# Re-tiling the routed experts' down projection from two halves of 88 hidden rows to 112 + 64 rows, with the tail's high and low parts stacked in one operand

A Trainium2 kernel in raw Bass, reviewed for correctness before it was run.

## The reference

~~~python
import numpy as np
import jax
import jax.numpy as jnp
def _softmax(x, axis=-1):
    return jax.nn.softmax(x, axis=axis)
def _gelu(x):
    return jax.nn.gelu(x, approximate=True)
def _silu(x):
    return jax.nn.silu(x)
def _sigmoid(x):
    return jax.nn.sigmoid(x)
def _layernorm(x, axis=-1, eps=1e-05):
    m = jnp.mean(x, axis=axis, keepdims=True)
    v = jnp.var(x, axis=axis, keepdims=True)
    return (x - m) / jnp.sqrt(v + eps)
def _scatter_add(tgt, idx, src, axis=0):
    return tgt.at[idx].add(src)
def _segment_sum(src, seg, n):
    return jax.ops.segment_sum(src, seg, n)
kernel_name = 'mk_adaln_d1_jaxref_r8_ba6dca'
def setup_inputs(seed: int=0):
    np.random.seed(seed)
    _w = jnp.asarray
    def _L0_attn_setup():
        import jax, jax.numpy as jnp
        import numpy as np
        DIM = 256
        HIDDEN = 256
        HEADS = 4
        HD = HIDDEN // HEADS
        EPS = 1e-06
        BATCH = 4
        SEQ = 256
        key = jax.random.key(seed)
        k0, k1, k2, k3 = jax.random.split(key, 4)
        s = 0.02
        x = jax.random.normal(k0, (BATCH, SEQ, DIM), dtype=jnp.float32)
        W_in = jax.random.normal(k1, (HIDDEN, DIM), dtype=jnp.float32) * s
        W_gate = jax.random.normal(k2, (4 * HIDDEN, HIDDEN), dtype=jnp.float32) * s
        b_gate = jnp.zeros((4 * HIDDEN,), dtype=jnp.float32)
        rms_w = jnp.ones((HD,), dtype=jnp.float32)
        W_out = jax.random.normal(k3, (DIM, HIDDEN), dtype=jnp.float32) * s
        return {'x': x, 'W_in': W_in, 'W_gate': W_gate, 'b_gate': b_gate, 'rms_w': rms_w, 'W_out': W_out}
    _L0_attn_in = _L0_attn_setup()
    def _L0_ffn_setup():
        import jax, jax.numpy as jnp
        import numpy as np
        H, I, E, TOP_K = (256, 176, 16, 6)
        IS = 352
        NORM_TOPK_PROB = False
        def _silu_and_mul(gate_up):
            d = gate_up.shape[-1] // 2
            g, u = (gate_up[..., :d], gate_up[..., d:])
            return jax.nn.silu(g) * u
        key = jax.random.key(seed)
        ks = jax.random.split(key, 6)
        s = 0.02
        return {'x': jax.random.normal(ks[0], (1, 256, H), jnp.float32), 'gate_w': jax.random.normal(ks[1], (E, H), jnp.float32) * s, 'w1': jax.random.normal(ks[2], (E, 2 * I, H), jnp.float32) * s, 'w2': jax.random.normal(ks[3], (E, H, I), jnp.float32) * s, 'shared_w1': jax.random.normal(ks[4], (2 * IS, H), jnp.float32) * s, 'shared_w2': jax.random.normal(ks[5], (H, IS), jnp.float32) * s}
    _L0_ffn_in = _L0_ffn_setup()
    _L0_c = _w((lambda *s: np.random.randn(*s).astype(np.float32) * 0.05)(4, 256))
    _L0_wmod = _w((lambda *s: np.random.randn(*s).astype(np.float32) * 0.05)(256, 6 * 256) * 256 ** (-0.5))
    _d = {'L0_attn_x': _L0_attn_in['x'], 'L0_attn_W_in': _L0_attn_in['W_in'], 'L0_attn_W_gate': _L0_attn_in['W_gate'], 'L0_attn_b_gate': _L0_attn_in['b_gate'], 'L0_attn_rms_w': _L0_attn_in['rms_w'], 'L0_attn_W_out': _L0_attn_in['W_out'], 'L0_ffn_gate_w': _L0_ffn_in['gate_w'], 'L0_ffn_w1': _L0_ffn_in['w1'], 'L0_ffn_w2': _L0_ffn_in['w2'], 'L0_ffn_shared_w1': _L0_ffn_in['shared_w1'], 'L0_ffn_shared_w2': _L0_ffn_in['shared_w2'], 'L0_c': _L0_c, 'L0_wmod': _L0_wmod}
    _x0 = _d['L0_attn_x']
    _d['L0_attn_x'] = jax.random.normal(jax.random.fold_in(jax.random.key(seed), 1), (4, 512, 256), dtype=_x0.dtype)
    del _x0
    return _d
def reference(L0_attn_x, L0_attn_W_in, L0_attn_W_gate, L0_attn_b_gate, L0_attn_rms_w, L0_attn_W_out, L0_ffn_gate_w, L0_ffn_w1, L0_ffn_w2, L0_ffn_shared_w1, L0_ffn_shared_w2, L0_c, L0_wmod):
    def _L0_attn_ref(x, W_in, W_gate, b_gate, rms_w, W_out):
        import jax, jax.numpy as jnp
        import numpy as np
        DIM = 256
        HIDDEN = 256
        HEADS = 4
        HD = HIDDEN // HEADS
        EPS = 1e-06
        BATCH = 4
        SEQ = 256
        B, L, _ = x.shape
        xp = x @ W_in.T
        gates = xp @ W_gate.T + b_gate
        gates = gates.reshape(B, L, HEADS, 4 * HD).transpose(0, 2, 1, 3)
        i_g, f_g, o_g, c_t = jnp.split(gates, 4, axis=-1)
        i_g = jnp.exp(i_g)
        f_g = jax.nn.sigmoid(f_g)
        o_g = jax.nn.sigmoid(o_g)
        c_t = jnp.tanh(c_t)
        tm = lambda a: jnp.moveaxis(a, 2, 0)
        def step(c, g):
            i, f, o, cd = g
            c = f * c + i * cd
            c_norm = c * jax.lax.rsqrt(jnp.mean(c * c, axis=-1, keepdims=True) + EPS) * rms_w
            h = o * jnp.tanh(c_norm)
            return (c, h)
        c0 = jnp.zeros((B, HEADS, HD), dtype=x.dtype)
        _, hs = jax.lax.scan(step, c0, (tm(i_g), tm(f_g), tm(o_g), tm(c_t)))
        h_out = jnp.moveaxis(hs, 0, 1).reshape(B, L, HIDDEN)
        return h_out @ W_out.T
    def _L0_ffn_ref(x, gate_w, w1, w2, shared_w1, shared_w2):
        import jax, jax.numpy as jnp
        import numpy as np
        H, I, E, TOP_K = (256, 176, 16, 6)
        IS = 352
        NORM_TOPK_PROB = False
        def _silu_and_mul(gate_up):
            d = gate_up.shape[-1] // 2
            g, u = (gate_up[..., :d], gate_up[..., d:])
            return jax.nn.silu(g) * u
        B, S, Hd = x.shape
        xf = x.reshape(-1, Hd)
        T = xf.shape[0]
        shared_out = _silu_and_mul(xf @ shared_w1.T) @ shared_w2.T
        logits = xf @ gate_w.T
        probs = jax.nn.softmax(logits.astype(jnp.float32), axis=-1)
        routing_weights, selected = jax.lax.top_k(probs, TOP_K)
        if NORM_TOPK_PROB:
            routing_weights = routing_weights / routing_weights.sum(-1, keepdims=True)
        combine = jnp.zeros((T, E), jnp.float32).at[jnp.arange(T)[:, None], selected].add(routing_weights).astype(x.dtype)
        gate_up = jnp.einsum('th,eoh->teo', xf, w1)
        act = _silu_and_mul(gate_up)
        moe_out = jnp.einsum('te,tei,ehi->th', combine, act, w2)
        return (moe_out + shared_out).reshape(B, S, Hd)
    x = L0_attn_x
    mod = (_silu(L0_c) @ L0_wmod).reshape(L0_c.shape[0], 6, 1, -1)
    sa, ca, ga, sb, cb, gb = (mod[:, 0], mod[:, 1], mod[:, 2], mod[:, 3], mod[:, 4], mod[:, 5])
    ga = (2 * (ga >= 0) - 1) * jnp.maximum(jnp.abs(ga), 0.25)
    gb = (2 * (gb >= 0) - 1) * jnp.maximum(jnp.abs(gb), 0.25)
    h = _layernorm(x, axis=-1) * (1 + ca) + sa
    x = x + ga * _L0_attn_ref(h, L0_attn_W_in, L0_attn_W_gate, L0_attn_b_gate, L0_attn_rms_w, L0_attn_W_out)
    h = _layernorm(x, axis=-1) * (1 + cb) + sb
    x = x + gb * _L0_ffn_ref(h, L0_ffn_gate_w, L0_ffn_w1, L0_ffn_w2, L0_ffn_shared_w1, L0_ffn_shared_w2)
    return x
_drawn_inputs = setup_inputs
def setup_inputs(seed=0):
    import zlib
    import numpy as np
    out = dict(_drawn_inputs(seed))
    spreads = {'L0_attn_b_gate': (0.0, 0.321), 'L0_attn_rms_w': (1.0, 0.6)}
    factors = {'L0_attn_W_in': 4.051,
     'L0_attn_W_gate': 3.961,
     'L0_ffn_gate_w': 8.0,
     'L0_ffn_w1': 8.0,
     'L0_ffn_w2': 8.0,
     'L0_ffn_shared_w1': 8.0,
     'L0_ffn_shared_w2': 8.0}
    for name, (base, spread) in spreads.items():
        noise = np.random.default_rng([zlib.crc32(name.encode()), seed]).standard_normal(out[name].shape)
        drawn = base * np.exp(spread * noise) if base else spread * noise
        out[name] = jnp.asarray(drawn.astype(out[name].dtype))
    for name, factor in factors.items():
        out[name] = (out[name] * factor).astype(out[name].dtype)
    return out
~~~

## The kernel before

This version passed the check below.

Parts that the change does not touch are left out, as marked.

~~~python
from contextlib import ExitStack
import numpy as np
import concourse.bass as bass
from concourse import mybir
F32 = mybir.dt.float32
F32R = mybir.dt.float32r
I32 = mybir.dt.int32
BF16 = mybir.dt.bfloat16
ALU = mybir.AluOpType
ACT = mybir.ActivationFunctionType
AX = mybir.AxisListType
P = 128
BATCH, SEQ, DIM = 4, 512, 256
HEADS, HEAD_DIM = 4, 64
EXPERTS, EXPERT_HIDDEN, TOP_K = 16, 176, 6
SHARED_HIDDEN = 352
LN_EPS, RMS_EPS, GATE_FLOOR = 1e-5, 1e-6, 0.25
KT = DIM // P
TT = SEQ // P
GATE_C, GATE_I, GATE_F, GATE_O = range(4)
REFERENCE_GATES = (3, 0, 1, 2)
HEADS_PER_TILE = P // HEAD_DIM
SHARED_SLOTS = -(-SHARED_HIDDEN // P)
ROUTED_SLOTS = EXPERTS * EXPERT_HIDDEN // P
SLOTS = SHARED_SLOTS + ROUTED_SLOTS
UP_COLS = KT * 2 * P
SLOT_COLS = UP_COLS + DIM
SHIFT_A, SCALE_A, GAIN_A, SHIFT_B, SCALE_B, GAIN_B = range(6)
MODS = 6
MAX8 = 8
BIG_PROB = 2.0
RSQRT_SEED = float(0x5F3759DF)
RSQRT_STEPS = 11
SHARED_COUNT = BATCH * SHARED_SLOTS
NORMS = KT * TT * HEADS_PER_TILE
PADDED = EXPERTS + MAX8 - TOP_K
TOKENS = BATCH * SEQ
REGION = TOKENS + P
DUMMY_ROW = EXPERTS * REGION
XS_ROWS = DUMMY_ROW + P
ID_COL = DIM
PROB_COL = DIM + 1
ROW_COLS = DIM + 1 + PADDED + 1
BLOCKS = (TOKENS * TOP_K + EXPERTS * (P - 1)) // P
REG_GROUP = 12
BLK_RING = 6
ID_RING = 8
HIDDEN_RING = 3
Y_RING = 4
ACCS = 3
SUM_RING = 4
PAD_GROUPS = 4
HALF = EXPERT_HIDDEN // 2
EXPERT_UP = KT * 2 * EXPERT_HIDDEN
EXPERT_DOWN = 2 * DIM
UP_HI, UP_LO, DOWN_HI, DOWN_LO = 0, EXPERT_UP, 2 * EXPERT_UP, 2 * EXPERT_UP + EXPERT_DOWN
EXPERT_COLS = 2 * EXPERT_UP + 2 * EXPERT_DOWN
KEPT, ZONE_A, ZONE_B, ZONE_C = 4, 7, 9, 12
LATE_BLOCK = 4
WARM_UP = 12
def up_pieces():
    pieces = []
    for e in range(EXPERTS):
        at = 0
        while at < EXPERT_HIDDEN:
            row = e * EXPERT_HIDDEN + at
            n = min(EXPERT_HIDDEN - at, P - row % P)
            pieces.append((e, row // P, row % P, row % P + n, at))
            at += n
    return pieces
def down_pieces(e):
    pieces = []
    for half in range(2):
        at = 0
        while at < HALF:
            row = e * EXPERT_HIDDEN + half * HALF + at
            n = min(HALF - at, P - row % P)
            pieces.append((half, at, at + n, row // P, row % P))
            at += n
    return pieces
UP_PIECES = up_pieces()
def gates(a):
    return [("split", a, 0), ("input_gates", a, 0), ("gated_input", a, 0), ("other_gates", a, 0), ("recurrence", a, 0),
            ("input_gates", a, 1), ("gated_input", a, 1), ("other_gates", a, 1)]
def cycle(a):
    b = a - 1
    stages = [
        ("load_wide", a), ("split", a, 0), ("ids", b), ("normed", b, 1),
        ("input_gates", a, 0), ("gated_input", a, 0), ("other_gates", a, 0), ("turn", b, 1), ("split", b, 1),
        ("recurrence", a, 0), ("input_gates", a, 1), ("logits", b), ("gated_input", a, 1), ("other_gates", a, 1),
        ("softmax", b), ("rows", b), ("recurrence", a, 1), ("select", b), ("shared_up", b, 0),
        ("mean_squares", a), ("shared_act", b, 0), ("rank", b), ("scatter", b), ("shared_up", b, 1),
        ("scale_w_out", a), ("spread", a), ("turn_spread", a), ("shared_act", b, 1),
        ("shared_up", b, 2), ("cell_out", a), ("normed", a + 1, 0), ("project", a), ("shared_act", b, 2),
        ("turn", a + 1, 0), ("stats", a, 1),
        ("shared_down", b, 0), ("shared_down", b, 1), ("shared_down", b, 2), ("store_shared", b)]
    return [stage for stage in stages if 0 <= stage[1] < BATCH]
def schedule():
    order = [
# ... lines 100 to 119 left out
    after(("stats", 3, 1), *[("load_expert", e) for e in range(KEPT, ZONE_B)])
    after(("rows", 3), *[("load_expert", e) for e in range(ZONE_B, ZONE_C)])
    after(("rank", 3), ("table",), *[("split_expert", e) for e in range(KEPT, KEPT + 2)])
    after(("shared_act", 3, 1), *[("split_expert", e) for e in range(KEPT + 2, ZONE_A)])
    after(("shared_act", 3, 2), *[("split_expert", e) for e in range(ZONE_A, ZONE_C)])
    return order
def adaln_program(nc, x_in, w_in, w_gate_t, b_gate, rms_w, w_out_t, router_t, shared_w, routed_w,
                  cond_t, w_mod, out):
    ctx = ExitStack()
    with ctx:
        def sb(name, shape, dt=F32, home=ctx):
            return home.enter_context(nc.sbuf_tensor(name, shape, dt))
        def sem(name):
            return ctx.enter_context(nc.semaphore(name))
        def bank(name):
            return ctx.enter_context(nc.psum_tensor(name, [P, SEQ], F32))
        mods_dram = nc.dram_tensor("mods_dram", [BATCH, 2 * DIM], F32, kind="Internal").ap()
        xs = nc.dram_tensor("xs", [XS_ROWS, ROW_COLS], F32, kind="Internal").ap()
        accs = [nc.dram_tensor(f"acc{i}", [REGION, DIM], F32, kind="Internal").ap() for i in range(ACCS)]
# ... lines 139 to 196 left out
        with ExitStack() as home:
# ... lines 198 to 203 left out
            w_scaled = [sb(f"w_scaled{i}", [P, KT, DIM], F32, home) for i in range(2)]
            scratches.append(Scratch(1, home))
            shared_up_hi = sb("shared_up_hi", [P, SHARED_SLOTS, UP_COLS], F32R, home)
            shared_up_lo = sb("shared_up_lo", [P, SHARED_SLOTS, UP_COLS], F32R, home)
            shared_down_w = sb("shared_down_w", [P, SHARED_SLOTS, DIM], F32, home)
            hidden = [sb(f"hidden{i}", [P, SEQ], F32, home) for i in range(HIDDEN_RING)]
            shared_rows = sb("shared_rows", [P, TT, DIM], F32, home)
            payload.append(sb("payload1", [P, TT, ROW_COLS], F32, home))
            earlier = sb("earlier", [P, P], BF16, home)
            NORM_KINDS = (("in", F32), ("seed", I32), ("y", I32), ("t", F32))
# ... lines 214 to 223 left out
            exp_inv = sb("exp_inv", [P, TT], F32, home)
            best8 = sb("best8", [P, TT, MAX8], F32, home)
            taken = sb("taken", [P, TT, PADDED], F32, home)
            mask = [sb(f"mask{i}", [P, TT, EXPERTS], BF16, home) for i in range(2)]
            mask_sum = sb("mask_sum", [P, EXPERTS], F32, home)
            place = sb("place", [P, TT, EXPERTS], F32, home)
            place8 = sb("place8", [P, TT, MAX8], F32, home)
            place_at = [sb(f"place_at{i}", [P, TT, MAX8], I32, home) for i in range(2)]
        mod_rows = scratches[1].gate_o[0:BATCH, 0]
        gain_sign, gain_abs = (scratches[1].gate_f[0:BATCH, i] for i in range(2))
        with ExitStack() as home:
            acc_rows = [[sb(f"acc_rows{i}_{k}", [P, TT // 2, DIM], F32, home) for k in range(ACCS)]
                        for i in range(SUM_RING)]
        experts = sb("experts", [P, EXPERTS, EXPERT_COLS], F32R)
        y_rows = [sb(f"y_rows{i}", [P, DIM]) for i in range(Y_RING)]
        act_t_hi = [sb(f"act_t_hi{i}", [HALF, 2 * P], F32R) for i in range(2)]
        act_t_lo = [sb(f"act_t_lo{i}", [HALF, 2 * P], F32R) for i in range(2)]
        h_t_hi = [sb(f"h_t_hi{i}", [P, DIM], F32R) for i in range(2)]
        h_t_lo = [sb(f"h_t_lo{i}", [P, DIM], F32R) for i in range(2)]
        block_act = [sb(f"block_act{i}", [P, EXPERT_HIDDEN]) for i in range(2)]
        matched = [sb(f"matched{i}", [P, EXPERTS]) for i in range(2)]
        weight_of = [sb(f"weight_of{i}", [P, 1]) for i in range(2)]
        row_ids = [sb(f"row_ids{i}", [P, 1], I32) for i in range(ID_RING)]
        pre = [[bank(f"pre{i}_{k}") for k in range(2)] for i in range(2)]
        gate_ps, up_ps = bank("gate_ps"), bank("up_ps")
        route_ps = [bank(f"route_ps{i}") for i in range(2)]
        combined_ps = [gate_ps, up_ps]
        mod_ps = route_ps[1][:, 0:4 * KT * BATCH]
        mod_rows_ps = pre[1][0][0:BATCH, :]
        h_t_ps, act_t_ps, both_ps, y_ps = pre[0], pre[1], [gate_ps, up_ps], route_ps
        def logits_ps(b):
            return route_ps[b % 2][:, 0:TT * EXPERTS]
        def rank_ps(b):
            return route_ps[b % 2][:, TT * EXPERTS:2 * TT * EXPERTS]
        count_ps = route_ps[0][:, 2 * TT * EXPERTS:2 * TT * EXPERTS + EXPERTS]
        table_ps = route_ps[0][:, 2 * TT * EXPERTS + EXPERTS:2 * TT * EXPERTS + EXPERTS + 2 * (BLOCKS + 1)]
# ... lines 260 to 280 left out
        def pair(name):
            return [sem(f"{name}{p}") for p in range(2)]
        stats_done, aggr_done, ln_steps, neg_mean_done, normed_done, turned, full_done, hi_done, lo_done = (
            pair(n) for n in ("stats_done", "aggr_done", "ln_steps", "neg_mean_done", "normed_done", "turned",
# ... lines 285 to 305 left out
        h_t_mm, h_t_hi_done, h_t_lo_done, weight_done, id_done, both_mm, block_tanh, block_silu, block_act_done = (
            sem(n) for n in ("h_t_mm", "h_t_hi_done", "h_t_lo_done", "weight_done", "id_done", "both_mm", "block_tanh",
                             "block_silu", "block_act_done"))
        act_t_mm, act_t_hi_done, act_t_lo_done, y_mm, y_done = (sem(n) for n in (
            "act_t_mm", "act_t_hi_done", "act_t_lo_done", "y_mm", "y_done"))
        acc_sum0, acc_sum1, acc_scaled, out_ready = (sem(n) for n in (
            "acc_sum0", "acc_sum1", "acc_scaled", "out_ready"))
        MOD_STEPS, MOD_ROW_STEPS = 2, 6
        CONSTS = 11 + HEADS_PER_TILE
        CHUNKS = 2 * BATCH
        NORM_STEPS = 1 + RSQRT_STEPS
        SCATTERS = 16 * TT * TOP_K
        TABLE_STEPS = 14
        order = schedule()
        def up_part(e, at):
            return experts[:, e, at:at + EXPERT_UP]
        def down_part(e, at):
            return experts[0:HALF, e, at:at + EXPERT_DOWN]
        def up_raw(e):
            return expert_raw[e][:, UP_LO:UP_LO + EXPERT_UP]
        def down_raw(e):
            return expert_raw[e][0:HALF, DOWN_LO:DOWN_LO + EXPERT_DOWN]
        def pad_group(e):
            return e * PAD_GROUPS // EXPERTS
        def added_by(i):
            return 16 * (i // ACCS + 1)
        x_in_rows = x_in.rearrange("b (t p) d -> b p t d", p=P)
        out_rows = out.rearrange("b (t p) d -> b p t d", p=P)
        w_mod_rows = w_mod.rearrange("(k p) m -> p k m", p=P)
        w_gate_rows = w_gate_t.rearrange("(k p) m -> p k m", p=P)
        FIRST_MODS = (SCALE_A + 1) * DIM
        up_parts_of = {e: [piece[1:] for piece in UP_PIECES if piece[0] == e] for e in range(EXPERTS)}
        down_parts_of = {e: down_pieces(e) for e in range(EXPERTS)}
        def sync(e):
            def load_wide(b):
                if b >= 2:
                    e.wait_ge(w_scaled_done, b - 1)
# ... lines 343 to 366 left out
                    e.wait_ge(shared_up_mm, SHARED_SLOTS * (BATCH - 1))
                elif x == ZONE_A:
                    e.wait_ge(projected, 2 * BATCH)
                elif x == ZONE_B:
                    e.wait_ge(rows_mm, 2 * BATCH)
                    e.wait_ge(lo_done[1], KT * BATCH)
                    e.wait_ge(scattered[0], SCATTERS * BATCH // 2)
                elif x == ZONE_C:
                    e.wait_ge(shared_stored, 16 * BATCH)
            def load_expert(x):
                home_free(x)
                up = up_raw(x).rearrange("p (n c) -> p n c", n=2 * KT)
                for s, a, b, at in up_parts_of[x]:
                    e.dma_start(up[:, :, at:at + b - a], routed_w[:, s, 0:UP_COLS].rearrange(
                        "p (n c) -> p n c", n=2 * KT)[:, :, a:b]).then_inc(pair_in[x // 2], 16)
                for half, a, b, s, row in down_parts_of[x]:
                    e.dma_start(expert_raw[x][a:b, DOWN_LO + half * DIM:DOWN_LO + (half + 1) * DIM],
                                routed_w[row:row + b - a, s, UP_COLS:SLOT_COLS]).then_inc(pair_in[x // 2], 16)
            def table():
                e.wait_ge(table_steps, 1)
                regs = [e.alloc_register(f"pad_at{i}") for i in range(EXPERTS)]
                e.load(regs, pad_at[0:1, :])
                for x in range(EXPERTS):
                    at = e.snap(regs[x], min_val=0, max_val=DUMMY_ROW - P)
                    e.dma_start(xs[bass.ds(at, P), :], pad_rows[:, :]).then_inc(pads_in[pad_group(x)], 16)
            e.dma_start(x_rows[0][:, :, :], x_in_rows[0]).then_inc(x_loaded[0], 16)
            e.dma_start(w_in_raw[:, :, :], w_in.rearrange("(k p) m -> p k m", p=P)).then_inc(w_in_in, 16)
            e.dma_start(w_gate_raw[:, :, 0:SEQ], w_gate_rows[:, :, 0:SEQ]).then_inc(w_gate_in[0], 16)
            e.dma_start(w_mod_raw[:, :, 0:FIRST_MODS], w_mod_rows[:, :, 0:FIRST_MODS]).then_inc(first_mods_in, 16)
            e.dma_start(w_gate_raw[:, :, SEQ:2 * SEQ], w_gate_rows[:, :, SEQ:2 * SEQ]).then_inc(w_gate_in[1], 16)
            e.dma_start(gate_bias[:, :], b_gate).then_inc(small_in, 16)
            for h in range(HEADS_PER_TILE):
# ... lines 399 to 412 left out
            e.wait_ge(cleared, 16 * (ACCS + 1))
            regs = [[e.alloc_register(f"row{j}_{i}") for i in range(REG_GROUP)] for j in range(2)]
            for i in range(BLOCKS):
                if i % REG_GROUP == 0:
                    n = min(REG_GROUP, BLOCKS - i)
                    e.load(regs[i // REG_GROUP % 2][0:n], row_table[0:1, i:i + n])
                if i == 0:
# ... lines 420 to 427 left out
                row = e.snap(regs[i // REG_GROUP % 2][i % REG_GROUP], min_val=0, max_val=DUMMY_ROW)
                e.dma_start(blk[i % BLK_RING][:, :], xs[bass.ds(row, P), :]).then_inc(blk_in[i % BLK_RING], 16)
                if i == BLK_RING - 1:
                    for x in range(ZONE_C, EXPERTS):
# ... lines 432 to 440 left out
            for n in range(CHUNKS + SUM_RING):
                if n >= SUM_RING:
                    b, rows = (n - SUM_RING) // 2, slice((n - SUM_RING) % 2 * 2, (n - SUM_RING) % 2 * 2 + 2)
                    e.wait_ge(out_ready, n - SUM_RING + 1)
                    e.dma_start(out_rows[b][:, rows, :], x_rows[b][:, rows, :]).then_inc(out_stored, 16)
                if n < CHUNKS:
                    load_sums(n)
            e.wait_ge(out_stored, 16 * CHUNKS)
        def tensor(e):
            emptied = {}
            def wait_emptied(ps):
                if id(ps) in emptied:
                    e.wait_ge(*emptied[id(ps)])
            def split_products(dst, pairs, start=True, stop=True):
                n = 0
                for (a_hi, a_lo), (b_hi, b_lo) in pairs:
# ... lines 457 to 559 left out
            def logits(b):
# ... lines 561 to 569 left out
                m.then_inc(logits_mm, 1)
            def rows(b):
                w, banks = scratches[b % 2], pre[b % 2]
                for half in range(2):
# ... lines 574 to 581 left out
            def rank(b):
# ... lines 583 to 591 left out
                e.matmul(ps, ones[:, :], carry[:, b:b + 1, :].broadcast_to([P, TT, EXPERTS]),
                         start=False, stop=True).then_inc(rank_mm, 1)
                emptied[id(route_ps[b % 2])] = (place_done, b + 1)
            def shared_up(b, s):
# ... lines 596 to 600 left out
                for part, ps, done, emptier in ((0, gate_ps, shared_gate_mm, silu_done), (1, up_ps, shared_up_mm, act_done)):
                    wait_emptied(ps)
                    pairs = []
                    for k in range(KT):
                        cols = slice((2 * k + part) * P, (2 * k + part + 1) * P)
                        pairs.append(((shared_up_hi[:, s, cols], shared_up_lo[:, s, cols]),
                                      (w.hi[:, k, :], w.lo[:, k, :])))
                    split_products(ps[:, :], pairs).then_inc(done, 1)
                    emptied[id(ps)] = (emptier, n + 1)
            def shared_down(b, s):
# ... lines 611 to 624 left out
            def table():
                e.wait_ge(carried, BATCH)
                wait_emptied(route_ps[0])
                e.matmul(count_ps, ones[:, :], carry[:, BATCH, :], start=True, stop=True).then_inc(count_mm, 1)
                e.wait_ge(table_steps, TABLE_STEPS)
                for i in range(2):
# ... lines 631 to 635 left out
            stages = dict(warm_up=warm_up, combine_weights=combine_weights, mods=mods, mod_rows=make_mod_rows,
                          turn=turn, input_gates=input_gates, other_gates=other_gates, mean_squares=mean_squares,
                          turn_spread=turn_spread, project=project, logits=logits, rows=rows, rank=rank, shared_up=shared_up,
                          shared_down=shared_down, table=table)
            for stage, *at in order:
                if stage in stages:
                    stages[stage](*at)
            regs = [[e.alloc_register(f"owner{j}_{i}") for i in range(REG_GROUP)] for j in range(2)]
            owners = {}
            def turn_block(i):
                ps = h_t_ps[i % 2]
# ... lines 647 to 651 left out
                for k in range(KT):
                    m = e.transpose(ps[:, k * P:(k + 1) * P], blk[i % BLK_RING][:, k * P:(k + 1) * P], ident[:, :])
                m.then_inc(h_t_mm, 1)
            def up_block(i):
                ps, x = both_ps[i % 2], min(i, EXPERTS - 1)
                if i % REG_GROUP == 0:
                    n = min(REG_GROUP, BLOCKS - i)
                    if i == 0:
                        e.wait_ge(tables_made, 2)
                    e.load(regs[i // REG_GROUP % 2][0:n], owner_table[0:1, i:i + n])
                owners[i] = e.snap(regs[i // REG_GROUP % 2][i % REG_GROUP], min_val=0, max_val=EXPERTS - 1)
                if i < EXPERTS:
                    e.wait_ge(expert_up_lo, x + 1)
                if i < 2:
                    wait_emptied(ps)
                else:
                    e.wait_ge(block_act_done, i - 1)
                e.wait_ge(h_t_lo_done, i + 1)
                split_products(ps[:, 0:2 * EXPERT_HIDDEN], [
                    ((h_t_hi[i % 2][:, k * P:(k + 1) * P], h_t_lo[i % 2][:, k * P:(k + 1) * P]),
                     tuple(experts[:, bass.ds(owners[i], 1), at + k * 2 * EXPERT_HIDDEN:at + (k + 1) * 2 * EXPERT_HIDDEN]
                           for at in (UP_HI, UP_LO))) for k in range(KT)]).then_inc(both_mm, 1)
            def turn_act(i):
                ps = act_t_ps[i % 2]
                if i < 2:
                    wait_emptied(ps)
                else:
                    e.wait_ge(act_t_lo_done, i - 1)
                e.wait_ge(block_act_done, i + 1)
                for half in range(2):
                    m = e.transpose(ps[0:HALF, half * P:(half + 1) * P],
                                    block_act[i % 2][:, half * HALF:(half + 1) * HALF], ident[:, :])
                m.then_inc(act_t_mm, 1)
            def down_block(i):
                ps, x = y_ps[i % 2], min(i, EXPERTS - 1)
                if i < EXPERTS:
                    e.wait_ge(expert_down_lo, x + 1)
                if i < 2:
                    wait_emptied(ps)
                else:
                    e.wait_ge(y_done, i - 1)
                e.wait_ge(act_t_lo_done, i + 1)
                split_products(ps[:, 0:DIM], [
                    ((act_t_hi[i % 2][:, half * P:(half + 1) * P], act_t_lo[i % 2][:, half * P:(half + 1) * P]),
                     tuple(experts[0:HALF, bass.ds(owners[i], 1), at + half * DIM:at + (half + 1) * DIM]
                           for at in (DOWN_HI, DOWN_LO))) for half in range(2)]).then_inc(y_mm, 1)
            for i in range(BLOCKS + 3):
                if i < BLOCKS:
                    turn_block(i)
                if 0 <= i - 1 < BLOCKS:
                    up_block(i - 1)
                if 0 <= i - 2 < BLOCKS:
                    turn_act(i - 2)
                if i - 3 >= 0:
                    down_block(i - 3)
        def scalar(e):
            def combine_weights(half):
                cols = slice(half * SEQ, (half + 1) * SEQ)
                for k in range(KT):
                    e.wait_ge(combined, half * KT + k + 1)
                    e.copy(w_gates_hi[:, k, cols], combined_ps[k][:, :]).then_inc(gates_hi_done, 1)
            def normed(b, p):
                w = scratches[b % 2]
# ... lines 715 to 727 left out
            def turn(b, p):
# ... lines 729 to 737 left out
                for k in range(KT):
# ... lines 739 to 742 left out
                    e.activation(w.hi[:, k, :], banks[k][:, :], ACT.Identity, bias=shift,
                                 scale=scale).then_inc(hi_done[p], 1)
            def rows(b):
                if b >= 2:
                    e.wait_ge(scattered[b % 2], SCATTERS * (b // 2))
# ... lines 748 to 790 left out
            def split_shared(s):
                if s == 0:
                    e.wait_ge(shared_in, 32)
                e.copy(shared_up_hi[:, s, :], shared_raw[:, s, :]).then_inc(shared_hi_done, 1)
            def shared_act(b, s):
                n = b * SHARED_SLOTS + s
# ... lines 797 to 800 left out
            def store_shared(b):
# ... lines 802 to 804 left out
                for half in range(2):
                    e.copy(shared_rows[:, half * 2:half * 2 + 2, :].rearrange("p t d -> p (t d)"),
                           pre[(b + 1) % 2][half][:, :]).then_inc(shared_taken, 1)
                e.wait_ge(shared_taken, 2 * (b + 1))
                e.dma_start(accs[0][b * SEQ:(b + 1) * SEQ, :].rearrange("(t p) d -> p t d", p=P),
                            shared_rows[:, :, :]).then_inc(shared_stored, 16)
            def split_expert(x):
                e.wait_ge(pair_in[x // 2], 16 * sum(len(up_parts_of[y]) + len(down_parts_of[y]) for y in (x, x ^ 1)))
                e.copy(up_part(x, UP_HI), up_raw(x)).then_inc(expert_up_hi, 1)
                e.copy(down_part(x, DOWN_HI), down_raw(x)).then_inc(expert_down_hi, 1)
            e.dma_start(cond[:, :, :], cond_t.rearrange("(k p) b -> p k b", p=P)).then_inc(cond_in, 16)
            e.wait_ge(cond_in, 16)
            e.activation(cond_tanh[:, :, :], cond[:, :, :], ACT.Tanh, scale=0.5).then_inc(cond_tanh_done, 1)
            stages = dict(combine_weights=combine_weights, turn=turn, input_gates=input_gates,
                          normed=normed, other_gates=other_gates, recurrence=recurrence, cell_out=cell_out, rows=rows,
                          logits=logits, split_shared=split_shared, shared_act=shared_act, store_shared=store_shared,
                          split_expert=split_expert)
# ... lines 822 to 824 left out
            def split_block(i):
                e.wait_ge(h_t_mm, i + 1)
                if i >= 2:
                    e.wait_ge(both_mm, i - 1)
                e.copy(h_t_hi[i % 2][:, :], h_t_ps[i % 2][:, 0:DIM]).then_inc(h_t_hi_done, 1)
                if i >= ID_RING:
                    e.wait_ge(added[(i - ID_RING) % ACCS], added_by(i - ID_RING))
                e.wait_ge(blk_in[i % BLK_RING], 16 * (i // BLK_RING + 1))
                e.copy(row_ids[i % ID_RING][:, :], blk[i % BLK_RING][:, ID_COL:ID_COL + 1].bitcast(I32)).then_inc(
                    id_done, 1)
            def tanh_block(i):
                e.wait_ge(both_mm, i + 1)
                if i >= 2:
                    e.wait_ge(act_t_mm, i - 1)
                e.activation(block_act[i % 2][:, :], both_ps[i % 2][:, 0:EXPERT_HIDDEN], ACT.Tanh,
                             scale=0.5).then_inc(block_tanh, 1)
            def split_act(i):
                e.wait_ge(act_t_mm, i + 1)
                if i >= 2:
                    e.wait_ge(y_mm, i - 1)
                e.copy(act_t_hi[i % 2][:, :], act_t_ps[i % 2][0:HALF, 0:2 * P]).then_inc(act_t_hi_done, 1)
            def take_y(i):
                e.wait_ge(y_mm, i + 1)
                if i >= Y_RING:
                    e.wait_ge(added[(i - Y_RING) % ACCS], added_by(i - Y_RING))
                e.copy(y_rows[i % Y_RING][:, :], y_ps[i % 2][:, 0:DIM]).then_inc(y_done, 1)
            for i in range(BLOCKS + 3):
                if i < BLOCKS:
                    split_block(i)
                if 0 <= i - 1 < BLOCKS:
                    tanh_block(i - 1)
                if 0 <= i - 2 < BLOCKS:
                    split_act(i - 2)
                if i - 3 >= 0:
                    take_y(i - 3)
                x = ZONE_C + (i - LATE_BLOCK) // 2
                if i >= LATE_BLOCK and i % 2 == 0 and x < EXPERTS:
                    split_expert(x)
        def vector(e):
# ... lines 864 to 869 left out
            def start_between(steps):
                settle()
                between[0] = steps
            def rsqrt(value, seed, y, tmp, done, count):
                yf = y.bitcast(F32)
                e.wait_ge(done, count)
                e.tensor_scalar(seed, value.bitcast(I32), 1, None, ALU.logical_shift_right).then_inc(done, 1)
                yield
                e.wait_ge(done, count + 1)
                e.tensor_scalar(y, seed, -1.0, RSQRT_SEED, ALU.mult, ALU.add).then_inc(done, 1)
                yield
                for n in range(3):
                    at = count + 2 + 3 * n
                    e.wait_ge(done, at)
                    e.tensor_tensor(tmp, value, yf, ALU.mult).then_inc(done, 1)
# ... lines 885 to 923 left out
            def combine_weights(half):
                cols = slice(half * SEQ, (half + 1) * SEQ)
                for k in range(KT):
                    e.wait_ge(gates_hi_done, half * KT + k + 1)
                    e.tensor_tensor(w_gates_lo[:, k, cols], combined_ps[k][:, :], w_gates_hi[:, k, cols].bitcast(F32),
                                    ALU.subtract).then_inc(gates_lo_done, 1)
                    beat()
            def make_half_bias():
# ... lines 932 to 967 left out
            def split(b, p):
                w = scratches[b % 2]
                for k in range(KT):
                    e.wait_ge(hi_done[p], KT * b + k + 1)
                    e.tensor_tensor(w.lo[:, k, :], w.h_full[:, k, :], w.hi[:, k, :].bitcast(F32),
                                    ALU.subtract).then_inc(lo_done[p], 1)
                    beat()
            def gated_input(b, k):
# ... lines 976 to 1024 left out
            def project(b):
                for half in range(2):
                    rows = x_rows[b][:, half * 2:half * 2 + 2, :].rearrange("p t d -> p (t d)")
                    e.wait_ge(projected, 2 * b + half + 1)
                    e.tensor_tensor(rows, rows, pre[b % 2][half][:, :], ALU.add).then_inc(residual_done, 1)
                    beat()
            def by_expert(v):
                return v.rearrange("p (t o) -> p t o", o=1).broadcast_to([P, TT, EXPERTS])
            def logits(b):
                scores = logits_ps(b).rearrange("p (t x) -> p t x", x=EXPERTS)
                e.wait_ge(logits_mm, b + 1)
                e.tensor_reduce(neg_max[:, :], scores, AX.X, ALU.max, negate=True).then_inc(neg_max_done, 1)
                beat()
                e.wait_ge(neg_max_done, b + 1)
# ... lines 1039 to 1102 left out
            def split_shared(s):
                e.wait_ge(shared_hi_done, s + 1)
                e.tensor_tensor(shared_up_lo[:, s, :], shared_raw[:, s, :], shared_up_hi[:, s, :].bitcast(F32),
                                ALU.subtract).then_inc(shared_lo_done, 1)
                beat()
            def table():
# ... lines 1109 to 1111 left out
                e.tensor_scalar(pad_at[:, :], count_ps, -1.0, None, ALU.add).then_inc(done, 1)
                e.tensor_tensor(count_f[:, :], count_ps, region_ends[:, :], ALU.subtract).then_inc(done, 1)
                e.wait_ge(done, 2)
                e.tensor_scalar(count_i[:, :], count_f[:, :], P - 1.0, None, ALU.add).then_inc(done, 1)
# ... lines 1116 to 1133 left out
                e.scalar_tensor_tensor(out=block_row[:, :], in0=owner[:, :], scalar=float(REGION),
                                       in1=blocks_before[:, :], op0=ALU.mult, op1=ALU.add).then_inc(done, 1)
                e.tensor_scalar(block_owner[:, :], owner[:, :], EXPERTS - 1.0, None, ALU.min).then_inc(done, 1)
                e.wait_ge(done, 11)
                e.tensor_scalar(block_row[:, :], block_row[:, :], float(DUMMY_ROW), None, ALU.min).then_inc(done, 1)
                e.tensor_scalar(spread_table[:, 0, :], ident[:, 0:BLOCKS + 1], block_owner[:, 0:1], None,
                                ALU.mult).then_inc(done, 1)
# ... lines 1141 to 1147 left out
            def split_expert(x):
                e.wait_ge(expert_up_hi, x + 1)
                e.tensor_tensor(up_part(x, UP_LO), up_raw(x), up_part(x, UP_HI).bitcast(F32),
                                ALU.subtract).then_inc(expert_up_lo, 1)
                beat()
                e.wait_ge(expert_down_hi, x + 1)
                e.tensor_tensor(down_part(x, DOWN_LO), down_raw(x),
                                down_part(x, DOWN_HI).bitcast(F32), ALU.subtract).then_inc(expert_down_lo, 1)
                beat()
            e.wait_ge(cond_tanh_done, 1)
# ... lines 1158 to 1169 left out
            def split_block(i):
# ... lines 1171 to 1173 left out
                e.tensor_tensor(h_t_lo[i % 2][:, :], h_t_ps[i % 2][:, 0:DIM], h_t_hi[i % 2][:, :].bitcast(F32),
                                ALU.subtract).then_inc(h_t_lo_done, 1)
            def weigh_block(i):
                if i >= 2:
# ... lines 1178 to 1180 left out
                e.wait_ge(blk_in[i % BLK_RING], 16 * (i // BLK_RING + 1))
                e.scalar_tensor_tensor(out=matched[i % 2][:, :], in0=expert_ids[:, :], scalar=owner_wide[:, i:i + 1],
                                       in1=blk[i % BLK_RING][:, PROB_COL:PROB_COL + EXPERTS], op0=ALU.is_equal,
                                       op1=ALU.mult, accum_out=weight_of[i % 2][:, :]).then_inc(weight_done, 1)
            def act_block(i):
                buf, ps = block_act[i % 2], both_ps[i % 2]
                e.wait_ge(block_tanh, i + 1)
                e.scalar_tensor_tensor(out=buf[:, :], in0=buf[:, :], scalar=1.0, in1=ps[:, 0:EXPERT_HIDDEN],
                                       op0=ALU.add, op1=ALU.mult).then_inc(block_silu, 1)
                e.wait_ge(block_silu, i + 1)
                e.wait_ge(weight_done, i + 1)
                e.scalar_tensor_tensor(out=buf[:, :], in0=buf[:, :], scalar=weight_of[i % 2][:, 0:1],
                                       in1=ps[:, EXPERT_HIDDEN:2 * EXPERT_HIDDEN], op0=ALU.mult,
                                       op1=ALU.mult).then_inc(block_act_done, 1)
            def split_act(i):
                e.wait_ge(act_t_hi_done, i + 1)
                if i >= 2:
                    e.wait_ge(y_mm, i - 1)
                e.tensor_tensor(act_t_lo[i % 2][:, :], act_t_ps[i % 2][0:HALF, 0:2 * P],
                                act_t_hi[i % 2][:, :].bitcast(F32), ALU.subtract).then_inc(act_t_lo_done, 1)
            for i in range(BLOCKS + 2):
                if i < BLOCKS:
                    split_block(i)
                    weigh_block(i)
                if 0 <= i - 1 < BLOCKS:
                    act_block(i - 1)
                if i - 2 >= 0:
                    split_act(i - 2)
                x = ZONE_C + (i - LATE_BLOCK) // 2
                if i >= LATE_BLOCK and i % 2 == 0 and x < EXPERTS:
                    split_expert(x)
            e.wait_ge(gain_b_in, 16)
            for n in range(CHUNKS):
                b, rows = n // 2, slice(n % 2 * 2, n % 2 * 2 + 2)
                first, second, third = (v[:, :, :] for v in acc_rows[n % SUM_RING])
                e.wait_ge(acc_in[n % SUM_RING], 16 * ACCS * (n // SUM_RING + 1))
# ... lines 1217 to 1222 left out
                e.wait_ge(acc_scaled, n + 1)
                e.tensor_tensor(x_rows[b][:, rows, :], x_rows[b][:, rows, :], first, ALU.add).then_inc(out_ready, 1)
        def gpsimd(e):
            def ids(b):
# ... lines 1227 to 1230 left out
            def scatter(b):
# ... lines 1232 to 1234 left out
                for t in range(TT):
                    for n in range(TOP_K):
                        e.indirect_dma_start(xs, bass.IndirectOffsetOnAxis(ap=place_at[b % 2][:, t, n:n + 1], axis=0),
                                             payload[b % 2][:, t, :], None).then_inc(scattered[b % 2], 16)
            e.memset(ident[:, :], 0.0).then_inc(zeroed, 1)
            e.memset(zero, 0.0).then_inc(zeroed, 1)
            e.memset(head_mean[:, :], 0.0).then_inc(zeroed, 1)
# ... lines 1242 to 1258 left out
            e.iota(expert_ids[:, :], [[1, EXPERTS]], base=0, channel_multiplier=0,
                   allow_small_or_imprecise_dtypes=True).then_inc(consts_made, 1)
            e.iota(region_ends[:, :], [[REGION, EXPERTS]], base=1, channel_multiplier=0,
                   allow_small_or_imprecise_dtypes=True).then_inc(consts_made, 1)
            e.iota(block_ids[:, :], [[0, 1]], base=0, channel_multiplier=1,
                   allow_small_or_imprecise_dtypes=True).then_inc(consts_made, 1)
            e.memset(half_of[:, :], 0.5).then_inc(consts_made, 1)
            e.memset(ones_16[:, :], 1.0).then_inc(consts_made, 1)
# ... lines 1267 to 1287 left out
        block.gpsimd(gpsimd)
def slot_weights(gate, up, down):
    rows = gate.shape[0]
    slots = -(-rows // P)
# ... lines 1292 to 1301 left out
def kernel(**inputs):
# ... lines 1303 to 1325 left out
    args = [nc.dram_tensor(n, v.shape, mybir.dt.from_np(v.dtype), kind="ExternalInput").ap()
            for n, v in arrays.items()]
    args.append(nc.dram_tensor("out", (BATCH, SEQ, DIM), F32, kind="ExternalOutput").ap())
# ... lines 1329 to 1331 left out
~~~

## The change

The down projection of each routed block contracted 176 hidden rows as two halves of 88, with three float32r products per half, so six matmuls. The new split takes 112 rows as a main tile and 64 as a tail tile. The tail's high part sits on partitions 0–63 and its low part on 64–127, against a weight tile that holds the same 64 rows twice, so one full-height matmul gives two of the three products. This leaves five matmuls per block, and the low-part subtraction of the main tile can start as soon as its high part has been copied.

~~~diff
--- before.py
+++ after.py
@@ -49,9 +49,10 @@
 Y_RING = 4
 ACCS = 3
 SUM_RING = 4
 PAD_GROUPS = 4
-HALF = EXPERT_HIDDEN // 2
+TAIL = P // 2
+MAIN = EXPERT_HIDDEN - TAIL
 EXPERT_UP = KT * 2 * EXPERT_HIDDEN
 EXPERT_DOWN = 2 * DIM
 UP_HI, UP_LO, DOWN_HI, DOWN_LO = 0, EXPERT_UP, 2 * EXPERT_UP, 2 * EXPERT_UP + EXPERT_DOWN
 EXPERT_COLS = 2 * EXPERT_UP + 2 * EXPERT_DOWN
@@ -69,14 +70,14 @@
             at += n
     return pieces
 def down_pieces(e):
     pieces = []
-    for half in range(2):
+    for tile, to, start, count in ((0, 0, 0, P), (1, 0, MAIN, TAIL), (1, TAIL, MAIN, TAIL)):
         at = 0
-        while at < HALF:
-            row = e * EXPERT_HIDDEN + half * HALF + at
-            n = min(HALF - at, P - row % P)
-            pieces.append((half, at, at + n, row // P, row % P))
+        while at < count:
+            row = e * EXPERT_HIDDEN + start + at
+            n = min(count - at, P - row % P)
+            pieces.append((tile, to + at, to + at + n, row // P, row % P))
             at += n
     return pieces
 UP_PIECES = up_pieces()
 def gates(a):
@@ -235,10 +236,10 @@
             acc_rows = [[sb(f"acc_rows{i}_{k}", [P, TT // 2, DIM], F32, home) for k in range(ACCS)]
                         for i in range(SUM_RING)]
         experts = sb("experts", [P, EXPERTS, EXPERT_COLS], F32R)
         y_rows = [sb(f"y_rows{i}", [P, DIM]) for i in range(Y_RING)]
-        act_t_hi = [sb(f"act_t_hi{i}", [HALF, 2 * P], F32R) for i in range(2)]
-        act_t_lo = [sb(f"act_t_lo{i}", [HALF, 2 * P], F32R) for i in range(2)]
+        act_t = [sb(f"act_t{i}", [P, 2 * P], F32R) for i in range(2)]
+        act_t_lo = [sb(f"act_t_lo{i}", [MAIN, P], F32R) for i in range(2)]
         h_t_hi = [sb(f"h_t_hi{i}", [P, DIM], F32R) for i in range(2)]
         h_t_lo = [sb(f"h_t_lo{i}", [P, DIM], F32R) for i in range(2)]
         block_act = [sb(f"block_act{i}", [P, EXPERT_HIDDEN]) for i in range(2)]
         matched = [sb(f"matched{i}", [P, EXPERTS]) for i in range(2)]
@@ -319,13 +320,13 @@
         order = schedule()
         def up_part(e, at):
             return experts[:, e, at:at + EXPERT_UP]
         def down_part(e, at):
-            return experts[0:HALF, e, at:at + EXPERT_DOWN]
+            return experts[:, e, at:at + EXPERT_DOWN]
         def up_raw(e):
             return expert_raw[e][:, UP_LO:UP_LO + EXPERT_UP]
         def down_raw(e):
-            return expert_raw[e][0:HALF, DOWN_LO:DOWN_LO + EXPERT_DOWN]
+            return expert_raw[e][:, DOWN_LO:DOWN_LO + EXPERT_DOWN]
         def pad_group(e):
             return e * PAD_GROUPS // EXPERTS
         def added_by(i):
             return 16 * (i // ACCS + 1)
@@ -378,10 +379,10 @@
                 up = up_raw(x).rearrange("p (n c) -> p n c", n=2 * KT)
                 for s, a, b, at in up_parts_of[x]:
                     e.dma_start(up[:, :, at:at + b - a], routed_w[:, s, 0:UP_COLS].rearrange(
                         "p (n c) -> p n c", n=2 * KT)[:, :, a:b]).then_inc(pair_in[x // 2], 16)
-                for half, a, b, s, row in down_parts_of[x]:
-                    e.dma_start(expert_raw[x][a:b, DOWN_LO + half * DIM:DOWN_LO + (half + 1) * DIM],
+                for tile, a, b, s, row in down_parts_of[x]:
+                    e.dma_start(expert_raw[x][a:b, DOWN_LO + tile * DIM:DOWN_LO + (tile + 1) * DIM],
                                 routed_w[row:row + b - a, s, UP_COLS:SLOT_COLS]).then_inc(pair_in[x // 2], 16)
             def table():
                 e.wait_ge(table_steps, 1)
                 regs = [e.alloc_register(f"pad_at{i}") for i in range(EXPERTS)]
@@ -677,12 +678,10 @@
                     wait_emptied(ps)
                 else:
                     e.wait_ge(act_t_lo_done, i - 1)
                 e.wait_ge(block_act_done, i + 1)
-                for half in range(2):
-                    m = e.transpose(ps[0:HALF, half * P:(half + 1) * P],
-                                    block_act[i % 2][:, half * HALF:(half + 1) * HALF], ident[:, :])
-                m.then_inc(act_t_mm, 1)
+                e.transpose(ps[:, 0:P], block_act[i % 2][:, 0:P], ident[:, :])
+                e.transpose(ps[0:TAIL, P:2 * P], block_act[i % 2][:, MAIN:EXPERT_HIDDEN], ident[:, :]).then_inc(act_t_mm, 1)
             def down_block(i):
                 ps, x = y_ps[i % 2], min(i, EXPERTS - 1)
                 if i < EXPERTS:
                     e.wait_ge(expert_down_lo, x + 1)
@@ -690,12 +689,16 @@
                     wait_emptied(ps)
                 else:
                     e.wait_ge(y_done, i - 1)
                 e.wait_ge(act_t_lo_done, i + 1)
-                split_products(ps[:, 0:DIM], [
-                    ((act_t_hi[i % 2][:, half * P:(half + 1) * P], act_t_lo[i % 2][:, half * P:(half + 1) * P]),
-                     tuple(experts[0:HALF, bass.ds(owners[i], 1), at + half * DIM:at + (half + 1) * DIM]
-                           for at in (DOWN_HI, DOWN_LO))) for half in range(2)]).then_inc(y_mm, 1)
+                main, main_lo, tail = act_t[i % 2][0:MAIN, 0:P], act_t_lo[i % 2][:, :], act_t[i % 2][:, P:2 * P]
+                def down(rows, at):
+                    return experts[0:rows, bass.ds(owners[i], 1), at:at + DIM]
+                e.matmul(ps[:, 0:DIM], main, down(MAIN, DOWN_HI), start=True, stop=False)
+                e.matmul(ps[:, 0:DIM], main, down(MAIN, DOWN_LO), start=False, stop=False)
+                e.matmul(ps[:, 0:DIM], main_lo, down(MAIN, DOWN_HI), start=False, stop=False)
+                e.matmul(ps[:, 0:DIM], tail, down(P, DOWN_HI + DIM), start=False, stop=False)
+                e.matmul(ps[:, 0:DIM], tail[0:TAIL], down(TAIL, DOWN_LO + DIM), start=False, stop=True).then_inc(y_mm, 1)
             for i in range(BLOCKS + 3):
                 if i < BLOCKS:
                     turn_block(i)
                 if 0 <= i - 1 < BLOCKS:
@@ -841,9 +844,10 @@
             def split_act(i):
                 e.wait_ge(act_t_mm, i + 1)
                 if i >= 2:
                     e.wait_ge(y_mm, i - 1)
-                e.copy(act_t_hi[i % 2][:, :], act_t_ps[i % 2][0:HALF, 0:2 * P]).then_inc(act_t_hi_done, 1)
+                e.copy(act_t[i % 2][0:MAIN, 0:P], act_t_ps[i % 2][0:MAIN, 0:P]).then_inc(act_t_hi_done, 1)
+                e.copy(act_t[i % 2][0:TAIL, P:2 * P], act_t_ps[i % 2][0:TAIL, P:2 * P]).then_inc(act_t_hi_done, 1)
             def take_y(i):
                 e.wait_ge(y_mm, i + 1)
                 if i >= Y_RING:
                     e.wait_ge(added[(i - Y_RING) % ACCS], added_by(i - Y_RING))
@@ -1192,13 +1196,16 @@
                 e.scalar_tensor_tensor(out=buf[:, :], in0=buf[:, :], scalar=weight_of[i % 2][:, 0:1],
                                        in1=ps[:, EXPERT_HIDDEN:2 * EXPERT_HIDDEN], op0=ALU.mult,
                                        op1=ALU.mult).then_inc(block_act_done, 1)
             def split_act(i):
-                e.wait_ge(act_t_hi_done, i + 1)
+                e.wait_ge(act_t_hi_done, 2 * i + 1)
                 if i >= 2:
                     e.wait_ge(y_mm, i - 1)
-                e.tensor_tensor(act_t_lo[i % 2][:, :], act_t_ps[i % 2][0:HALF, 0:2 * P],
-                                act_t_hi[i % 2][:, :].bitcast(F32), ALU.subtract).then_inc(act_t_lo_done, 1)
+                e.tensor_tensor(act_t_lo[i % 2][:, :], act_t_ps[i % 2][0:MAIN, 0:P],
+                                act_t[i % 2][0:MAIN, 0:P].bitcast(F32), ALU.subtract)
+                e.wait_ge(act_t_hi_done, 2 * i + 2)
+                e.tensor_tensor(act_t[i % 2][TAIL:P, P:2 * P], act_t_ps[i % 2][0:TAIL, P:2 * P],
+                                act_t[i % 2][0:TAIL, P:2 * P].bitcast(F32), ALU.subtract).then_inc(act_t_lo_done, 1)
             for i in range(BLOCKS + 2):
                 if i < BLOCKS:
                     split_block(i)
                     weigh_block(i)
~~~

## The check

The check is the build for the chip, then a run in the instruction-level simulator with its race detector on. The run must end, and the outputs must be finite and agree with the reference within bounds. The ways it can end:

A. it passes
B. a data race: two accesses to the same memory (SBUF, PSUM or DRAM) that nothing orders, a PSUM bank conflict among them
C. a semaphore race: a wait that different increments can meet, or an increment or clear that is not ordered with a wait and can change what the wait sees
D. deadlock or hang: instructions wait on each other for ever, whether the build finds the cycle, the simulator stops, or the run times out
E. NaN or inf turns up in an output or on the way
F. wrong values: finite, but they differ from the reference by more than the check allows
G. a read of memory that was never written or still holds another tile's data, or an access out of bounds
H. the build refuses the kernel: no space, an operand or instruction that the hardware rules do not allow, or a check of the builder such as low-precision accumulation
I. the chip stops the program with an error

## The review, before the run

**PSUM bank `act_t_ps[i % 2]` (least trusted).** TensorE writes both transposes into one bank: columns 0–127 on all partitions, and columns 128–255 on partitions 0–63.

ScalarE now reads the bank with two copies, and each adds 1 to `act_t_hi_done`. VectorE waits only for `e.wait_ge(act_t_hi_done, 2 * i + 1)`, which is the first copy. It then reads `act_t_ps[i % 2][0:MAIN, 0:P]`. Nothing orders that read against ScalarE's second copy, which reads `act_t_ps[i % 2][0:TAIL, P:2 * P]`.

The columns differ, but both accesses are in the same 2 KiB bank and share quadrants 0 and 1. The Trainium skill's page "PSUM — Partial Sum Buffer" says two engines in one bank and quadrant at once collide, reads against reads included. The old code had one copy and one subtract, strictly ordered.

In steady state `act_block(i - 1)` may hide the overlap, because VectorE is busy while both copies run. It cannot hide it at the end. In the last trip VectorE goes from `split_act(109)` straight to `split_act(110)` with no `act_block` between. It is then likely to be parked on value 221, and the end of copy one releases both engines together. Waiting for `2 * i + 2` before the first subtract would order them.

**Missing increment on the first subtract.** The write of `act_t_lo` has no `then_inc`. TensorE relies on `act_t_lo_done` from the second subtract. VectorE is a FIFO and the second subtract comes later, so this should be covered. It is the only non-TensorE compute instruction shown without its own increment, so some doubt remains.

**`act_t`.**
- ScalarE overwrites it after `y_mm >= i - 1`, so `down_block(i - 2)` has finished. That block had itself waited for the VectorE subtracts.
- TensorE reads it after `act_t_lo_done >= i + 1`. That follows `act_t_hi_done >= 2i + 2`, so both copies and both low parts are in place.

**Counts.** BLOCKS = 14320 // 128 = 111. `act_t_hi_done` ends at 222 and `act_t_lo_done` at 111. One engine raises each in order, so no wait is ambiguous. `turn_act` still waits for `act_t_lo_done >= i - 1`. No new cycle appears.

**Weights.**
- Tile 0 receives expert rows 0–127. Tile 1 receives rows 112–175 on partitions 0–63 and again on 64–127.
- All 128 partitions × 512 columns of the raw down part are therefore written before `split_expert` reads them.
- The last row is 15·176 + 175 = 2815, inside 22 slots.
- The `pair_in` wait is computed from `len(down_parts_of[y])`, so the extra pieces are counted.
- Partitions 88–127 of the down columns are newly used. The up part already spans every partition under the same `home_free` waits.

**Products.**
- Main: hi·hi, hi·lo and lo·hi over 112 rows.
- Tail: the K=128 matmul gives hi·hi + lo·hi. `tail[0:TAIL]` with `DOWN_LO + DIM` gives hi·lo.
- Only the first matmul has `start=True` and only the last has `stop=True`. The terms equal the old ones, so values should hold.

**Operand rules.**
- The tail subtract reads partitions 0–63 and writes 64–127, with quadrant-aligned starts and only one SBUF tensor input.
- K of 112, 128 and 64 all start at partition 0.
- Every float32r operand is written as float32r by ScalarE or VectorE.

**Space.** `act_t_lo` shrinks by 512 bytes per buffer, so SBUF use falls.

**Transposes.** Both go into one bank as before and neither accumulates. Rows 112–127 of the first are written and never read.

Chances: A 0.36, B 0.53, C 0.01, D 0.02, E 0.01, F 0.02, G 0.02, H 0.02, I 0.01.

Forecast: B

## The result

The version failed with a data race.

~~~text
PsumBankConflict: PSUM bank conflict (core 0): DVE READ(pre1_0) and the earlier Activation READ(pre1_0) both use PSUM bank 2, partitions 0-31, and nothing orders them: the earlier instruction is Activation instruction #199 and engine DVE is only synchronized with Activation instructions through #198. Two engines may not access one 2048-byte PSUM bank within the same 32-partition quadrant at the same time, reads included and whether or not their bytes overlap (here partitions 0-63 on Activation and 0-111 on DVE): the bank is one single-ported RAM per partition and the hardware does not arbitrate. On trn2 the NEFF runs to completion and NRT reports TRAINIUM_NC_ERROR_TYPE_PSUM_COLLISION (NRT_EXEC_COMPLETED_WITH_ERR, code 1004), a colliding read can return corrupted data and a colliding Activation or DVE write is mostly dropped; measured for every pairing of a PE write, an Activation read or write and a DVE read or write in one block, clean across quadrants and across banks. Order the two with a semaphore wait, or put them on different banks. (neuron-cc's scheduler fences such pairs, in a pass concourse does not run; Tile serializes the accesses to each PSUM bank.)
Prior Instruction I-10883 : ACT TensorCopy out=[dt.float32r@act_t0_set+128:[[256, 64], [1, 128]]] in=[dt.float32@pre1_0_set+128:[[512, 64], [1, 128]]]  update:S[act_t_hi_done]++1
Current Instruction I-13460 : DVE TensorTensor wait:S[act_t_hi_done]>=1 out=[dt.float32r@act_t_lo0_set:[[128, 112], [1, 128]]] in=[dt.float32@pre1_0_set:[[512, 112], [1, 128]], dt.float32@act_t0_set:[[256, 112], [1, 128]]] op=AluOpType.subtract 
~~~

## The repair

A later version passed the same check. Against the failing version:

~~~diff
--- before.py
+++ after.py
@@ -839,19 +839,19 @@
                 e.wait_ge(both_mm, i + 1)
                 if i >= 2:
                     e.wait_ge(act_t_mm, i - 1)
                 e.activation(block_act[i % 2][:, :], both_ps[i % 2][:, 0:EXPERT_HIDDEN], ACT.Tanh,
                              scale=0.5).then_inc(block_tanh, 1)
             def split_act(i):
                 e.wait_ge(act_t_mm, i + 1)
                 if i >= 2:
                     e.wait_ge(y_mm, i - 1)
-                e.copy(act_t[i % 2][0:MAIN, 0:P], act_t_ps[i % 2][0:MAIN, 0:P]).then_inc(act_t_hi_done, 1)
+                e.copy(act_t[i % 2][0:MAIN, 0:P], act_t_ps[i % 2][0:MAIN, 0:P])
                 e.copy(act_t[i % 2][0:TAIL, P:2 * P], act_t_ps[i % 2][0:TAIL, P:2 * P]).then_inc(act_t_hi_done, 1)
             def take_y(i):
                 e.wait_ge(y_mm, i + 1)
                 if i >= Y_RING:
                     e.wait_ge(added[(i - Y_RING) % ACCS], added_by(i - Y_RING))
                 e.copy(y_rows[i % Y_RING][:, :], y_ps[i % 2][:, 0:DIM]).then_inc(y_done, 1)
             for i in range(BLOCKS + 3):
                 if i < BLOCKS:
                     split_block(i)
@@ -1191,24 +1191,23 @@
                 e.wait_ge(block_tanh, i + 1)
                 e.scalar_tensor_tensor(out=buf[:, :], in0=buf[:, :], scalar=1.0, in1=ps[:, 0:EXPERT_HIDDEN],
                                        op0=ALU.add, op1=ALU.mult).then_inc(block_silu, 1)
                 e.wait_ge(block_silu, i + 1)
                 e.wait_ge(weight_done, i + 1)
                 e.scalar_tensor_tensor(out=buf[:, :], in0=buf[:, :], scalar=weight_of[i % 2][:, 0:1],
                                        in1=ps[:, EXPERT_HIDDEN:2 * EXPERT_HIDDEN], op0=ALU.mult,
                                        op1=ALU.mult).then_inc(block_act_done, 1)
             def split_act(i):
-                e.wait_ge(act_t_hi_done, 2 * i + 1)
+                e.wait_ge(act_t_hi_done, i + 1)
                 if i >= 2:
                     e.wait_ge(y_mm, i - 1)
                 e.tensor_tensor(act_t_lo[i % 2][:, :], act_t_ps[i % 2][0:MAIN, 0:P],
                                 act_t[i % 2][0:MAIN, 0:P].bitcast(F32), ALU.subtract)
-                e.wait_ge(act_t_hi_done, 2 * i + 2)
                 e.tensor_tensor(act_t[i % 2][TAIL:P, P:2 * P], act_t_ps[i % 2][0:TAIL, P:2 * P],
                                 act_t[i % 2][0:TAIL, P:2 * P].bitcast(F32), ALU.subtract).then_inc(act_t_lo_done, 1)
             for i in range(BLOCKS + 2):
                 if i < BLOCKS:
                     split_block(i)
                     weigh_block(i)
                 if 0 <= i - 1 < BLOCKS:
                     act_block(i - 1)
                 if i - 2 >= 0:
~~~

## Which parts matter

Each of these was run through the same check:

- only the part of the repair at lines 848 to 848 (from `e.copy(act_t[i % 2][0:MAIN, 0:P], act_t_ps[i % 2][0:MAIN, 0:P]).then_i`) of the failing version: deadlocked ("DeadlockException: Deadlock detected! / simulate(): machine quiescent with 9 timeline(s) still parked — deadlock: /   core 0 I-10910: parked on SemWait { wait: SyncWait { sync_type: semaphore, id: 244, ant_name: Some("y_mm"), wait_mode: sem_ge_imm, wait_value: Some(2), wait_reg: None }, receive_overhead_ns: 8 }")
- only the part of the repair at lines 1200 to 1200 (from `e.wait_ge(act_t_hi_done, 2 * i + 1)`) of the failing version: failed with a data race, as before
- only the part of the repair at lines 1205 to 1205 (from `e.wait_ge(act_t_hi_done, 2 * i + 2)`) of the failing version: failed with a data race, as before
- the repair without its part at lines 848 to 848 (from `e.copy(act_t[i % 2][0:MAIN, 0:P], act_t_ps[i % 2][0:MAIN, 0:P]).then_i`) of the failing version: failed with a data race, as before
- the repair without its part at lines 1200 to 1200 (from `e.wait_ge(act_t_hi_done, 2 * i + 1)`) of the failing version: deadlocked ("DeadlockException: Deadlock detected! / simulate(): machine quiescent with 6 timeline(s) still parked — deadlock: /   core 0 I-10927: parked on SemWait { wait: SyncWait { sync_type: semaphore, id: 244, ant_name: Some("y_mm"), wait_mode: sem_ge_imm, wait_value: Some(3), wait_reg: None }, receive_overhead_ns: 8 }")
- the repair without its part at lines 1205 to 1205 (from `e.wait_ge(act_t_hi_done, 2 * i + 2)`) of the failing version: deadlocked ("DeadlockException: Deadlock detected! / simulate(): machine quiescent with 9 timeline(s) still parked — deadlock: /   core 0 I-10910: parked on SemWait { wait: SyncWait { sync_type: semaphore, id: 244, ant_name: Some("y_mm"), wait_mode: sem_ge_imm, wait_value: Some(2), wait_reg: None }, receive_overhead_ns: 8 }")

## Why

**The fault.** In ScalarE's `split_act`, two copies read one PSUM bank, `act_t_ps[i % 2]`. The first takes columns 0–127 of partitions 0–111. The second takes columns 128–255 of partitions 0–63. Each ends in `.then_inc(act_t_hi_done, 1)`.

VectorE's `split_act` waits for `e.wait_ge(act_t_hi_done, 2 * i + 1)`, which the first copy alone satisfies. It then reads `act_t_ps[i % 2][0:MAIN, 0:P]`. Nothing orders that read against the second copy.

**The message.** The stopped instruction carries `wait:S[act_t_hi_done]>=1`. Since 2 * i + 1 = 1, this is block 0, and `pre1_0` is `act_t_ps[0]`. The prior instruction writes `act_t0_set+128`, so it is the second copy, numbered #199. The two copies are adjacent in the code, so #198 is the first copy, which is as far as VectorE is synchronized. The byte ranges are disjoint. The conflict is over the bank and the shared partitions 0–63.

**The repair.** It counts one increment per block, raised by the second copy, and VectorE waits for `i + 1` before either subtract. ScalarE's copies run in order, so that increment also covers the first copy. This is a real ordering, so it cures the fault. The price is that the main subtract no longer overlaps the tail copy.

All three lines belong to it, because they change one count together:
- With the first copy's increment kept, value 1 still means only that the first copy is done. All three runs that kept it raced.
- With line 848 changed but `2 * i + 2` kept, the waits outrun one increment per block. On ScalarE, `take_y(1)` comes before `split_act(3)` and waits for `y_mm` 2. TensorE's `down_block(1)` needs `act_t_lo_done` 2. VectorE's `split_act(1)` is waiting for `act_t_hi_done` 4, which only `split_act(3)` raises. This closes the loop, and it agrees with the printed `wait_value: Some(2)`.
- With only `2 * i + 1` kept, block 1 can still pass: it waits for 3, and `split_act(2)` is reachable. Block 2 waits for 5, raised by `split_act(4)`, which stands behind `take_y(2)` on ScalarE. `take_y(2)` waits for `y_mm` 3 from `down_block(2)`, which needs block 2's low part. The printed value is 3.

A smaller repair would keep both increments and move the `2 * i + 2` wait ahead of the first subtract (not run).

**No part in it.** The first subtract has no increment in either version, and the repaired version passes. The re-tiled weights, the five matmuls and the stacked tail operand are also unchanged in the version that passes.

**Not settled.** The message says that nothing orders the two reads. It does not say that they overlapped in simulated time. The mapping of the deadlocked instruction numbers to calls is inferred from the code and the printed wait values, not printed.

## On a chip

It could do harm whenever the two reads overlap. The Trainium skill's page "PSUM — Partial Sum Buffer" reports that a ScalarE read and a VectorE read of one bank and quadrant raise `PSUM_COLLISION` (status 1004) even at disjoint columns, and that colliding reads mostly return wrong data. The code lets both engines go on at the end of the first copy, but nothing shown measures whether they would overlap on a chip.

## The review in hindsight

The forecast was right. The deciding step was "Nothing orders that read against ScalarE's second copy, which reads `act_t_ps[i % 2][0:TAIL, P:2 * P]`", followed by looking at bank and quadrant instead of columns. The fix it named, waiting for `2 * i + 2` first, is sound in ordering but was not run.

One argument was weak: "In steady state `act_block(i - 1)` may hide the overlap". The review then looked for the last block, with value 221, as the place where the overlap shows. The checker objected at block 0, with value 1, because it asks what orders the accesses and not when they happen to run. Busy work on VectorE supplies no order against a later ScalarE instruction, so this was no reason to leave 0.36 on a pass.

The doubt over the missing increment on the first subtract was groundless as far as the check goes: the passing version also lacks it.

## What to carry to other kernels

When one PSUM read is split into several, and a consumer on another engine is released after the first piece, check the remaining pieces against the consumer by bank and 32-partition quadrant, not by column. Two reads count as a conflict.

Judge by semaphore order and not by likely timing: work that happens to keep one engine busy does not by itself order it against another engine.

When the number of increments per trip changes, change every wait on that semaphore with it. Here each partial change either raced or deadlocked a few blocks in.
